# A change to a kernel

A Trainium2 kernel in raw Bass. Each change is traced through the code before it is run; then its result is given, and at the end why.

## The inputs

The reference program's inputs, by name, type and shape:

~~~text
x: float32 [1, 2048, 256]
ctx_1024: float32 [1, 1601, 256]
mask_BxSxS2_ik0: int32 [1, 2048, 1601]
g_xattn: float32 [2]
g_ffn: float32 [2]
L0_xattn_wq: float32 [256, 256]
L0_xattn_bq: float32 [256]
L0_xattn_wk: float32 [256, 256]
L0_xattn_bk: float32 [256]
L0_xattn_wv: float32 [256, 256]
L0_xattn_bv: float32 [256]
L0_xattn_wo: float32 [256, 256]
L0_xattn_bo: float32 [256]
L0_ffn_w1s: float32 [256, 1024]
L0_ffn_w2s: float32 [256, 1024]
L0_ffn_w3s: float32 [1024, 256]
L0_ffn_W1: float32 [8, 256, 1024]
L0_ffn_W2: float32 [8, 256, 1024]
L0_ffn_W3: float32 [8, 1024, 256]
L0_ffn_Wg: float32 [256, 8]
L1_xattn_wq: float32 [256, 256]
L1_xattn_bq: float32 [256]
L1_xattn_wk: float32 [256, 256]
L1_xattn_bk: float32 [256]
L1_xattn_wv: float32 [256, 256]
L1_xattn_bv: float32 [256]
L1_xattn_wo: float32 [256, 256]
L1_xattn_bo: float32 [256]
L1_ffn_W_gate_router: float32 [256, 8]
L1_ffn_expert_bias: float32 [8]
L1_ffn_Wg: float32 [8, 256, 192]
L1_ffn_Wu: float32 [8, 256, 192]
L1_ffn_Wd: float32 [8, 192, 256]
L1_ffn_Wg_s: float32 [256, 192]
L1_ffn_Wu_s: float32 [256, 192]
L1_ffn_Wd_s: float32 [192, 256]
~~~

## The kernel

This version passes the check below. Parts that the changes do not touch are left out, as marked.

~~~python
from contextlib import ExitStack
import concourse.bass as bass
from concourse import mybir
F32 = mybir.dt.float32
BF16 = mybir.dt.bfloat16
I32 = mybir.dt.int32
ALU = mybir.AluOpType
ACT = mybir.ActivationFunctionType
AX = mybir.AxisListType
P = 128
T = 2048
D = 256
S = 1601
H = 16
DK = D // H
DB = D // P
QT = T // P
KT = -(-S // P)
CH = 512
NC = T // CH
HALF = 1024
PART = 3
ROWS = 6 * DK
AUG = ROWS + PART
PIECES = [(0, 401), (401, 400), (801, 400), (1201, 400)]
# ... lines 26 to 28 left out
E = 8
RING = 3
assert sum(n for _, n in PIECES) == S
def keys_of(kt):
    return min(P, S - kt * P)
def wait(eng, sem, value, apart=False):
# ... lines 35 to 41 left out
class Scope:
# ... lines 43 to 45 left out
    def sb(self, name, shape, dt):
        return self.ctx.enter_context(self.nc.sbuf_tensor(f"{self.stage}_{name}", shape, dt))
    def ps(self, name, shape, dt):
        return self.ctx.enter_context(self.nc.psum_tensor(f"{self.stage}_{name}", shape, dt))
# ... lines 50 to 53 left out
def clear_semaphores(nc):
    numbers = sorted(set(Scope.used))
    Scope.used.clear()
    runs = []
    for n in numbers:
        if runs and runs[-1][1] == n:
            runs[-1][1] = n + 1
        else:
            runs.append([n, n + 1])
    with nc.Block() as block:
        @block.gpsimd
        def _(pool):
            for first, end in runs:
                pool.sem_clear(range(first, end))
def make_constants(nc, io, const):
    with ExitStack() as ctx:
        sc = Scope(nc, ctx, "const")
        filled, made, gates_in, gated = sc.sem("filled"), sc.sem("made"), sc.sem("gates_in"), sc.sem("gated")
        raw = sc.sb("raw_gates", [P, 4], F32)
        block = ctx.enter_context(nc.Block())
        @block.gpsimd
        def _(pool):
            pool.memset(const["ident"][:, :], 0.0).then_inc(filled, 1)
            pool.memset(const["ident_bf"][:, :], 0.0).then_inc(filled, 1)
            for n, m in enumerate((const["ident"], const["ident_bf"])):
                pool.wait_ge(filled, n + 1)
                pool.affine_select(out=m[:, :], in_=m[:, :], compare_op=ALU.not_equal, fill=1.0, base=0,
                                   pattern=[[-1, P]], channel_multiplier=1).then_inc(made, 1)
            pool.memset(const["ones"][:, :], 1.0).then_inc(filled, 1)
            pool.memset(const["zeros"][:, :], 0.0).then_inc(made, 1)
            pool.memset(const["earlier"][:, :], 1.0).then_inc(filled, 1)
            pool.wait_ge(filled, 4)
            pool.affine_select(out=const["earlier"][:, :], in_=const["earlier"][:, :], compare_op=ALU.is_gt, fill=0.0,
                               base=0, pattern=[[1, P]], channel_multiplier=-1).then_inc(made, 1)
            pool.wait_ge(made, 4)
            for n in range(const["number"].shape[1]):
                pool.memset(const["number"][:, n:n + 1], float(n)).then_inc(made, 1)
        @block.sync
        def _(sp):
            for n, g in enumerate(("g_xattn", "g_ffn")):
                sp.dma_start(raw[:, 2 * n:2 * n + 2],
                             io[g].rearrange("(a n) -> a n", a=1).broadcast_to([P, 2])).then_inc(gates_in, 16)
        @block.scalar
        def _(act):
            act.wait_ge(gates_in, 32)
            act.activation(const["gates"][:, :], raw[:, :], ACT.Tanh).then_inc(gated, 1)
# ... lines 100 to 106 stand in the diff
        b_nat = sc.sb("b_nat", [2 * DB * 2, P], F32)
        c_nat = sc.sb("c_nat", [P, KT, D], F32)
        c_t = sc.sb("c_t", [P, DB, S], F32)
        wk_t = sc.sb("wk_t", [P, 2, DB, D], F32)
        wv_t = sc.sb("wv_t", [P, DB, 2, D], F32)
        bv = sc.sb("bv", [P, 2, D], F32)
        k_full = sc.sb("k_full", [P, DB, S], F32)
        k_rest = sc.sb("k_rest", [P, DB, S], F32)
        k_part = sc.sb("k_part", [P, PART, DB, S], BF16)
        v_out = sc.sb("v_out", [P, VR, 2, D], F32)
        raw = sc.sb("raw", [P, 2, S], I32)
        tile_sum = sc.sb("tile_sum", [P, S], BF16)
        ones = sc.sb("ones", [P, 1], BF16)
        bank = [sc.ps(f"bank{n}", [P, CH], F32) for n in range(4)]
        w_in = [sc.sem(f"w_in_{w}") for w in order]
        b_in, bv_in = sc.sem("b_in"), sc.sem("bv_in")
        c_in = [sc.sem(f"c_in{n}") for n in range(LOADS)]
        turned, copied = sc.sem("turned"), sc.sem("copied")
        b_turned, b_copied = sc.sem("b_turned"), sc.sem("b_copied")
        c_turned, c_copied = sc.sem("c_turned"), sc.sem("c_copied")
        k_ready, k_copied = sc.sem("k_ready"), sc.sem("k_copied")
        v_ready, v_added = sc.sem("v_ready"), sc.sem("v_added")
        v_stored = [sc.sem(f"v_stored{n}") for n in range(VR)]
        split = sc.sem("split")
        k_stored = [sc.sem(f"k_stored{b}") for b in range(DB)]
        landed = [sc.sem("landed0"), sc.sem("landed1")]
# ... lines 133 to 138 stand in the diff
        def _(pool):
            pool.memset(ones[:, :], 1.0).then_inc(one_made, 1)
            pool.wait_ge(made, 1)
            pool.tensor_copy(tile_sum[:, :], mask_q[:, 0]).then_inc(merged, 1)
            for t in range(1, QT):
                pool.wait_ge(made, t + 1)
                pool.wait_ge(merged, t)
                pool.tensor_tensor(tile_sum[:, :], tile_sum[:, :], mask_q[:, t], ALU.add).then_inc(merged, 1)
        @block.sync
        def _(sp):
            def load_mask(t):
                if t >= 2:
                    sp.wait_ge(made, t - 1)
                sp.dma_start(raw[:, t % 2], io["mask_BxSxS2_ik0"][0, t * P:(t + 1) * P, :]).then_inc(landed[t % 2], 16)
            for n, name in enumerate(names):
                sp.dma_start(w_nat[:, n], io[name].rearrange("(b p) d -> p b d", p=P)).then_inc(w_in[n // 2], 16)
# ... lines 155 to 171 stand in the diff
                sp.wait_ge(k_stored[b], 16 * 2 * PART)
        @block.tensor
        def _(pe):
            def turn_weight(n):
                pe.wait_ge(w_in[n // 2], 32)
                if n >= 2:
                    pe.wait_ge(copied, n - 1)
                for db in range(DB):
                    for eb in range(DB):
                        last = pe.transpose(bank[n % 2][:, db * D + eb * P:db * D + (eb + 1) * P],
                                            w_nat[:, n, eb, db * P:(db + 1) * P], const["ident"][:, :])
                last.then_inc(turned, 1)
            for kt in range(KT):
                load = min(kt // per, LOADS - 1)
                pe.wait_ge(c_in[load], 16 if load < LOADS - 1 else 32)
                if kt >= 2:
                    pe.wait_ge(c_copied, kt - 1)
                kn = keys_of(kt)
                for db in range(DB):
                    last = pe.transpose(bank[2 + kt % 2][:, db * P:db * P + kn], c_nat[0:kn, kt, db * P:(db + 1) * P],
                                        const["ident"][0:kn, 0:kn])
                last.then_inc(c_turned, 1)
            pe.wait_ge(b_in, 64)
# ... lines 195 to 202 stand in the diff
                kn = keys_of(kt)
                for db in range(DB):
# ... lines 205 to 219 stand in the diff
            pe.wait_ge(one_made, 1)
            pe.wait_ge(b_copied, 1)
            pe.wait_ge(merged, QT)
            for kt in range(KT):
                kn = keys_of(kt)
                pe.matmul(unseen[0:kn, kt:kt + 1], tile_sum[:, kt * P:kt * P + kn], ones[:, :], start=True, stop=True)
        @block.scalar
        def _(act):
            for n in range(LOADS):
                a, b = n * per, min((n + 1) * per, KT - 1)
                act.dma_start(c_nat[:, a:b], io["ctx_1024"][0, a * P:b * P, :].rearrange("(t p) d -> p t d", p=P))\
                    .then_inc(c_in[n], 16)
            act.dma_start(c_nat[0:keys_of(KT - 1), KT - 1], io["ctx_1024"][0, (KT - 1) * P:S, :])\
                .then_inc(c_in[LOADS - 1], 16)
            for n, name in enumerate(["L0_xattn_bq", "L0_xattn_bk", "L1_xattn_bq", "L1_xattn_bk"]):
                act.dma_start(b_nat[DB * n:DB * n + DB, :], io[name].rearrange("(b p) -> b p", p=P)).then_inc(b_in, 16)
            for l in range(2):
                for dst, name in ((bv[:, l], f"L{l}_xattn_bv"), (const["bo"][:, l], f"L{l}_xattn_bo")):
# ... lines 238 to 244 stand in the diff
            act.activation(const["bqk"][:, :], unseen[:, 0:4 * DB], ACT.Copy).then_inc(b_copied, 1)
            for n in range(4):
                copy_weight(n)
            act.wait_ge(b_copied, 1)
            for n, (l, b, c) in enumerate(chunks):
                k0, kn = PIECES[c]
                act.wait_ge(k_ready, n + 1)
                if c == 0 and l == 1:
                    act.wait_ge(split, 5 * b + 2)
                act.activation(k_full[:, b, k0:k0 + kn], bank[n % 2][:, 0:kn], ACT.Identity,
                               bias=const["bqk"][:, (2 * l + 1) * DB + b:(2 * l + 1) * DB + b + 1]).then_inc(k_copied, 1)
            for n in range(4, NW):
                copy_weight(n)
        @block.vector
        def _(dve):
            def convert(t):
                dve.wait_ge(landed[t % 2], 16 * (t // 2 + 1))
                dve.tensor_scalar(mask_q[:, t], raw[:, t % 2], 0.0, NEG, ALU.is_equal, ALU.mult).then_inc(made, 1)
            for kt in range(KT):
                kn = keys_of(kt)
                dve.wait_ge(c_turned, kt + 1)
# ... lines 266 to 271 stand in the diff
                dve.wait_ge(v_ready, kt + 1)
                if kt >= VR:
# ... lines 274 to 287 stand in the diff
    dve.tensor_tensor(rest, full, parts[0], ALU.subtract).then_inc(split, 1)
    dve.wait_ge(split, base + 2)
    dve.tensor_copy(parts[1], rest).then_inc(split, 1)
    dve.wait_ge(split, base + 3)
    dve.tensor_tensor(rest, rest, parts[1], ALU.subtract).then_inc(split, 1)
    dve.wait_ge(split, base + 4)
    dve.tensor_copy(parts[2], rest).then_inc(split, 1)
class Keys:
    def __init__(self, first, size, pieces, late, maxima_at):
        self.first, self.S, self.pieces = first, size, pieces
        self.KT = -(-size // P)
        self.late = late
        self.maxima_at = maxima_at
        self.copy_at = late + 1
        self.sums_at = min(late + 2, self.KT - 1)
        assert sum(n for _, n in pieces) == size and self.KT % RING == 1
    def keys_of(self, kt):
        return min(P, self.S - kt * P)
    def slice(self, k0, size):
        return slice(k0, k0 + size) if isinstance(self.first, int) else bass.ds(self.first + k0, size)
FAR = 4096.0
def find_ends(dve, unseen, key, score, ends, numbered, scored):
    kl = keys_of(KT - 1)
    for n, far in enumerate((FAR, -FAR)):
        dve.memset(score[:, n, KT - 1:KT], far).then_inc(scored, 1)
        dve.tensor_scalar(score[:, n, 0:KT - 1], unseen[:, 0:KT - 1], NEG * (T - 0.5), far, ALU.is_lt, ALU.mult)\
            .then_inc(scored, 1)
    dve.wait_ge(scored, 4)
    for n, far in enumerate((FAR, -FAR)):
        dve.tensor_scalar(score[0:kl, n, KT - 1:KT], unseen[0:kl, KT - 1:KT], NEG * (T - 0.5), far, ALU.is_lt, ALU.mult)\
            .then_inc(scored, 1)
    dve.wait_ge(scored, 6)
    dve.wait_ge(numbered, 2)
    for n in range(2):
        dve.tensor_tensor(score[:, n], score[:, n], key[:, :], ALU.add).then_inc(scored, 1)
    dve.wait_ge(scored, 8)
    dve.tensor_reduce(ends[:, 0:1], score[:, 0], AX.X, ALU.min).then_inc(scored, 1)
    dve.tensor_reduce(ends[:, 1:2], score[:, 1], AX.X, ALU.max).then_inc(scored, 1)
def find_window(dve, turned, choice, window, ends_turned, stepped):
    first, last, start, fits, room = (choice[:, n:n + 1] for n in range(5))
    dve.wait_ge(ends_turned, 1)
    dve.tensor_reduce(first, turned[:, 0], AX.X, ALU.min).then_inc(stepped, 1)
    dve.tensor_reduce(last, turned[:, 1], AX.X, ALU.max).then_inc(stepped, 1)
# ... lines 331 to 339 left out
def prepare_mask(nc, const, keys, mask_all, mask_q, mask_k):
    with ExitStack() as ctx:
        sc = Scope(nc, ctx, f"mask{keys.KT}")
        KT = keys.KT
        FIRST = min(8, KT)
        turn = [sc.ps(f"turn{n}", [P, 2 * FIRST * P], BF16) for n in range(2)]
        cut, turned, copied = sc.sem("cut"), sc.sem("turned"), sc.sem("copied")
# ... lines 347 to 356 left out
        def _(pe):
            for t in range(QT):
                if not whole:
                    pe.wait_ge(cut, t + 1)
                if t >= 2:
                    pe.wait_ge(copied, len(runs) * (t - 1))
                for kt in range(KT):
                    kn = keys.keys_of(kt)
                    last = pe.transpose(turn[t % 2][0:kn, kt * P:(kt + 1) * P], mask_q[:, t, kt * P:kt * P + kn],
# ... lines 366 to 368 left out
        def _(act):
            for t in range(QT):
                act.wait_ge(turned, t + 1)
                src = turn[t % 2][:, :].rearrange("p (k q) -> p k q", q=P)
                for p, a, b in runs:
                    act.activation(mask_k[0:p, a:b, t * P:(t + 1) * P], src[0:p, a:b], ACT.Copy).then_inc(copied, 1)
def normalise(nc, const, stage, src, x_nt, x_n):
    with ExitStack() as ctx:
# ... lines 377 to 384 left out
        bank = [sc.ps(f"bank{n}", [P, CH], F32) for n in range(4)]
# ... lines 386 to 388 left out
        copied = [sc.sem("copied_dve"), sc.sem("copied_act")]
# ... lines 390 to 396 left out
        def copy_out(n, copy, eng):
            eng.wait_ge(turned, n + 1)
            copy(x_nt[:, :, 2 * n * P:2 * (n + 1) * P].rearrange("p b (t q) -> p t b q", t=2),
                 bank[n % 4][:, :].rearrange("p (t b q) -> p t b q", t=2, b=DB)).then_inc(copied[n % 2], 1)
# ... lines 401 to 426 left out
        def _(pe):
            for n in range(QT // 2):
                if n >= 4:
                    pe.wait_ge(copied[n % 2], (n - 4) // 2 + 1)
                for t in (2 * n, 2 * n + 1):
                    pe.wait_ge(scaled, t + 1)
                    for b in range(DB):
                        last = pe.transpose(bank[n % 4][:, ((t % 2) * DB + b) * P:((t % 2) * DB + b + 1) * P],
                                            x_n[:, t, b * P:(b + 1) * P], const["ident"][:, :])
                last.then_inc(turned, 1)
def project_queries(nc, const, scratch, l, x_nt, unseen=None, window=None):
    with ExitStack() as ctx:
# ... lines 439 to 441 left out
        part = sc.sb("part", [P, PART, DB, T], BF16)
        bias = sc.sb("bias", [P, DB], F32)
        bank = [sc.ps(f"bank{n}", [P, CH], F32) for n in range(4)]
        ready, added, split, stored = sc.sem("ready"), sc.sem("added"), sc.sem("split"), sc.sem("stored")
# ... lines 446 to 453 left out
        tiles = [(b, c) for b in range(DB) for c in range(NC)]
# ... lines 455 to 462 left out
        @block.tensor
        def _(pe):
            for n, (b, c) in enumerate(tiles):
                if n >= 4:
                    pe.wait_ge(added, n - 3)
                for db in range(DB):
                    last = pe.matmul(bank[n % 4][:, :], const["wq_t"][:, l, db, b * P:(b + 1) * P],
                                     x_nt[:, db, c * CH:(c + 1) * CH], start=(db == 0), stop=(db == DB - 1))
                last.then_inc(ready, 1)
            if unseen is not None:
                pe.wait_ge(scored, 10)
                for n in range(2):
                    last = pe.transpose(turned[:, n], ends[:, n:n + 1], const["ident"][:, :])
                last.then_inc(ends_turned, 1)
        @block.scalar
        def _(act):
            act.activation(bias[:, :], const["bqk"][:, 2 * l * DB:(2 * l + 1) * DB], ACT.Copy, scale=scale)\
                .then_inc(bias_ready, 1)
            act.wait_ge(bias_ready, 1)
            for n, (b, c) in enumerate(tiles):
                act.wait_ge(ready, n + 1)
                act.activation(full[:, b, c * CH:(c + 1) * CH], bank[n % 4][:, :], ACT.Identity, bias=bias[:, b:b + 1],
                               scale=scale).then_inc(added, 1)
        @block.vector
        def _(dve):
            if unseen is not None:
                find_ends(dve, unseen, key, score, ends, numbered, scored)
            for n, (b, c) in enumerate(halves):
                at = slice(c * CH, (c + 2) * CH)
                dve.wait_ge(added, 2 * (n + 1))
                split_parts(dve, full[:, b, at], rest[:, b, at], [part[:, k, b, at] for k in range(PART)], split, 5 * n)
            if unseen is not None:
                find_window(dve, turned, choice, window, ends_turned, stepped)
        @block.sync
        def _(sp):
            for n, (b, c) in enumerate(halves):
                at = slice(c * CH, (c + 2) * CH)
                for k in range(PART):
                    sp.wait_ge(split, 5 * n + (1, 3, 5)[k])
                    sp.dma_start(scratch["q"][k, b * P:(b + 1) * P, at], part[:, k, b, at]).then_inc(stored, 16)
            sp.wait_ge(stored, 16 * len(halves) * PART)
def attend(nc, const, scratch, l, keys, attn, row_max, mask_q=None, mask_k=None):
# ... lines 505 to 510 stand in the diff
        q_st = sc.sb("q_st", [AUG, RING, T], BF16)
        values = sc.sb("values", [P, KT, D], F32)
        v_st = sc.sb("v_st", [P, RING, KT, VW], F32)
        probs = sc.sb("probs", [P, RING, T], F32)
        piece_max = sc.sb("piece_max", [P, RING, QT, NP], F32)
        junk = sc.sb("junk", [P, RING, PIECES[0][1]], BF16)
        m_rest = sc.sb("m_rest", [QT, P], F32)
        m_part = sc.sb("m_part", [QT, RING, PART, P], BF16)
        o_sb = sc.sb("o_sb", [P, CH], F32)
        inv_sum = sc.sb("inv_sum", [P, RING, NC, NC], F32)
        s_bank = [sc.ps(f"s_bank{n}", [P, HALF], F32) for n in range(2)]
        p_bank = [sc.ps(f"p_bank{n}", [P, CH], F32) for n in range(RING)]
        o_bank = sc.ps("o_bank", [P, CH], F32)
        stack_in = [sc.sem(f"stack_in{n}") for n in range(RING)]
        values_in = sc.sem("values_in")
        cleared = sc.sem("cleared")
        tail_zero = sc.sem("tail_zero")
        fixed = sc.sem("fixed")
        v_ready = sc.sem("v_ready")
        entry_ready = sc.sem("entry_ready")
        entry_done = sc.sem("entry_done")
        max_ready = sc.sem("max_ready")
        max_split = sc.sem("max_split")
        max_in = sc.sem("max_in")
        score_ready = sc.sem("score_ready")
        exp_done = sc.sem("exp_done")
        pv_done = sc.sem("pv_done")
        o_copied = sc.sem("o_copied")
        inverted = sc.sem("inverted")
        block = ctx.enter_context(nc.Block())
        LOADS = 9
        GROUPS_K = [(0, 3), (3, 2), (5, 1)]
        GROUPS_Q = [(0, 0), (1, 0), (2, 0), (3, 1), (4, 1), (5, 2)]
        PER = QT * NP
        cuts = [PER * s // KT for s in range(KT + 1)]
        ENTRIES = PER + 2
        assert ENTRIES % RING == 0
        def entries(mx, tail, fresh):
            steps, n = [], 0
            for s in range(KT):
                now = list(range(cuts[s], cuts[s + 1])) if mx else []
                if fresh and s == keys.maxima_at[0]:
                    now.insert(keys.maxima_at[1] if mx else 0, "maxima")
                now += ["sums"] * (s == keys.sums_at and tail)
                steps.append([(what, n + k) for k, what in enumerate(now)])
# ... lines 556 to 564 left out
            return p_bank[ring_of(i, n)]
        def iterations(eng, body):
            def once(i):
                body(i, i % RING, i < H, i >= 2, 1 <= i <= H)
            for i in range(4):
                once(i)
            with eng.Fori(4, H - RING + 1, RING) as j:
                for u in range(RING):
                    body(j + u, (4 + u) % RING, True, True, True)
            for i in range(H, H + 2):
                once(i)
        def score_step(i, slot, s, tail, fresh):
            if s < LATE:
                return (i - 2, (slot - 2) % RING, KT - LATE + s) if tail else None
            return (i - 1, (slot - 1) % RING, s - LATE) if fresh and s < KT else None
        def pv_step(i, slot, s, tail, fresh):
            if s <= LATE:
                return (i - 2, (slot - 2) % RING, KT - LATE + s - 1) if tail else None
            return (i - 1, (slot - 1) % RING, s - 1 - LATE) if fresh else None
        @block.sync
        def _(sp):
            def load(h, slot):
                ch = bass.ds(h * DK, DK)
                for g, n in GROUPS_K:
                    sp.dma_start(k_st[g * DK:(g + n) * DK, slot], scratch["k"][l, 0:n, ch, keys.slice(0, S)]).then_inc(stack_in[slot], 16)
                for g, n in GROUPS_Q:
                    sp.dma_start(q_st[g * DK:(g + 1) * DK, slot], scratch["q"][n, ch, :]).then_inc(stack_in[slot], 16)
            load(0, 0)
            for kt in range(KT):
                if kt == KT - 1 and tail_rows < P:
                    sp.wait_ge(tail_zero, 1)
                sp.dma_start(values[0:keys_of(kt), kt], scratch["v"][l, keys.slice(kt * P, keys_of(kt)), :])\
                    .then_inc(values_in, 16)
            def body(i, slot, mx, tail, fresh):
                if fresh:
                    wait(sp, max_split, i * 3)
                    prev = (slot - 1) % RING
                    for n in range(PART):
                        sp.dma_start(q_st[ROWS + n:ROWS + n + 1, prev].rearrange("a (t q) -> a t q", q=P),
                                     m_part[:, prev, n, :]).then_inc(max_in, 16)
                if not isinstance(i, int) or i + 1 < H:
                    if tail:
                        wait(sp, score_ready, (i - 1) * (2 * KT), apart=True)
# ... lines 608 to 630 stand in the diff
                pool.memset(values[:, KT - 1], 0.0).then_inc(tail_zero, 1)
                pool.wait_ge(tail_zero, 1)
            pool.memset(k_st[ROWS:AUG, :, :], 1.0).then_inc(fixed, 1)
            pool.wait_ge(fixed, 1)
            pool.memset(v_st[:, :, :, DK:DK + 1], 1.0).then_inc(fixed, 1)
            pool.memset(v_st[:, :, :, DK + 1:VW], 0.0).then_inc(fixed, 1)
            pool.wait_ge(values_in, 16 * KT)
            def body(i, slot, mx, tail, fresh):
                if mx:
                    if not isinstance(i, int) or i >= RING:
                        wait(pool, pv_done, (i - 2) * KT, apart=True)
                    pool.tensor_copy(v_st[:, slot, :, 0:DK], values[:, :, bass.ds(i * DK, DK)]).then_inc(v_ready, 1)
            iterations(pool, body)
        @block.tensor
        def _(pe):
            pe.wait_ge(fixed, 3)
            def entry(i, slot, what, n):
                wait(pe, entry_done, entries_before(i) + (n - RING + 1))
                bank = bank_of(i, n)
                if what == "maxima":
                    wait(pe, max_ready, i)
                    last = pe.transpose(bank[0:QT, 0:P], row_max[:, (slot - 1) % RING, :], const["ident"][:, :])
                elif what == "sums":
                    wait(pe, o_copied, i - 1)
                    for b in range(NC):
                        last = pe.transpose(bank[:, b * P:(b + 1) * P], o_sb[:, b * P:(b + 1) * P],
                                            const["ident"][:, :])
                else:
                    t, c = divmod(what, NP)
                    k0, kn = PIECES[c]
                    last = pe.matmul(bank[:, 0:kn], q_st[0:ROWS, slot, t * P:(t + 1) * P],
                                     k_st[0:ROWS, slot, k0:k0 + kn], start=True, stop=True)
                last.then_inc(entry_ready, 1)
            def scores(h, hs, kt, half):
                kn = keys_of(kt)
                if not isinstance(h, int) or 2 * (KT * h + kt) + half >= 2:
                    wait(pe, exp_done, h * (2 * KT) + (2 * kt + half - 1))
                for c in range(2):
                    q0 = half * HALF + c * CH
                    out = s_bank[half][0:kn, c * CH:(c + 1) * CH]
                    last = pe.matmul(out, k_st[:, hs, kt * P:kt * P + kn], q_st[:, hs, q0:q0 + CH],
                                     start=True, stop=not masked)
                    if masked:
                        last = pe.matmul(out, const["ident_bf"][0:kn, 0:kn], mask_k[0:kn, kt, q0:q0 + CH],
                                         start=False, stop=True)
                last.then_inc(score_ready, 1)
            def times_values(h, hs, kt):
                kn = keys_of(kt)
# ... lines 679 to 683 left out
                for c in range(NC):
                    last = pe.matmul(o_bank[c * VW:(c + 1) * VW, :], v_st[0:kn, hs, kt, :],
                                     probs[0:kn, (kt + hs) % RING, c * CH:(c + 1) * CH],
                                     start=(kt == 0), stop=(kt == KT - 1), tile_position=(0, c * VW))
                last.then_inc(pv_done, 1)
            def body(i, slot, mx, tail, fresh):
# ... lines 690 to 692 left out
                for s in range(KT):
                    now, before = score_step(i, slot, s, tail, fresh), pv_step(i, slot, s, tail, fresh)
                    if now and now[2] == 0:
                        wait(pe, max_in, i * (16 * PART))
# ... lines 697 to 712 left out
        def _(act):
            def body(i, slot, mx, tail, fresh):
                sums_at = number_of_sums(not isinstance(i, int) or i <= H, True, True)
                for s in range(KT):
# ... lines 717 to 722 left out
                    if now:
                        h, hs, kt = now
                        kn = keys_of(kt)
                        if not isinstance(h, int) or KT * h + kt >= RING:
                            wait(act, pv_done, h * KT + (kt - 2))
                        for half in range(2):
                            wait(act, score_ready, h * (2 * KT) + (2 * kt + half + 1))
                            act.activation(probs[0:kn, (kt + hs) % RING, half * HALF:(half + 1) * HALF],
                                           s_bank[half][0:kn, :], ACT.Exp).then_inc(exp_done, 1)
            iterations(act, body)
        @block.vector
        def _(dve):
            def piece(i, slot, what, n):
                t, c = divmod(what, NP)
                k0, kn = PIECES[c]
                dst = piece_max[:, slot, t, c:c + 1]
                wait(dve, entry_ready, entries_before(i) + (n + 1), apart=masked)
                if masked:
                    dve.tensor_tensor_reduce(junk[:, ring_of(i, n), 0:kn], bank_of(i, n)[:, 0:kn],
                                             mask_q[:, t, k0:k0 + kn], 1.0, -3.0e38, ALU.add, ALU.max, dst)\
                        .then_inc(entry_done, 1)
                else:
                    dve.tensor_reduce(dst, bank_of(i, n)[:, 0:kn], AX.X, ALU.max).then_inc(entry_done, 1)
# ... lines 746 to 782 left out
def attend_masked(nc, const, scratch, everything, attn, row_max, mask_all, window):
# ... lines 784 to 786 left out
    with nc.If(fits == 1):
        enter_branch(nc)
        with ExitStack() as masks:
# ... lines 790 to 793 left out
            attend(nc, const, scratch, 0, keys, attn, row_max, mask_q, mask_k)
    with nc.Else():
        enter_branch(nc)
        with ExitStack() as masks:
# ... lines 798 to 800 left out
            attend(nc, const, scratch, 0, everything, attn, row_max, mask_all, mask_k)
    clear_semaphores(nc)
def project_out(nc, const, l, attn, row_max, x_src, x_dst):
    with ExitStack() as ctx:
# ... lines 805 to 813 left out
        copied = sc.sem("copied")
# ... lines 815 to 826 left out
        def _(pe):
            def turn(n):
                if n >= 4:
                    pe.wait_ge(copied, n - 3)
# ... lines 831 to 836 left out
            for n in range(QT // 2):
                if n + 1 < QT // 2:
                    turn(n + 1)
                pe.wait_ge(copied, n + 1)
                for t in (2 * n, 2 * n + 1):
                    if t >= 4:
                        pe.wait_ge(with_bias, t - 3)
                    for b in range(DB):
                        last = pe.matmul(y_bank[t % 4][:, :], a_t[:, b, t * P:(t + 1) * P], const["wo_t"][:, l, b],
# ... lines 846 to 848 left out
        def _(act):
            for n in range(QT // 2):
                act.wait_ge(turned, n + 1)
                act.activation(a_t[:, :, 2 * n * P:2 * (n + 1) * P].rearrange("p b (t q) -> p t b q", t=2),
                               t_bank[n % 4][:, :].rearrange("p (t b q) -> p t b q", t=2, b=DB), ACT.Copy)\
                    .then_inc(copied, 1)
# ... lines 855 to 874 left out
class Moe:
    def __init__(self, l):
        self.l = l
        self.F, self.FW = (1024, 128) if l == 0 else (192, 96)
        self.FT = self.F // self.FW
        self.HW = min(CH, self.F)
        self.HV = self.F // self.HW
        self.K = l + 1
        self.NS = (self.K * T + E * (P - 1)) // P
        self.pre = f"L{l}_ffn_"
        self.up = [("w1s", "W1"), ("w2s", "W2")] if l == 0 else [("Wg_s", "Wg"), ("Wu_s", "Wu")]
        self.down = ("w3s", "W3") if l == 0 else ("Wd_s", "Wd")
        self.router = "Wg" if l == 0 else "W_gate_router"
        self.func = ACT.Gelu if l == 0 else ACT.Silu
def route_and_share(nc, io, const, scratch, m, x_nt, x_n, acc, place, weight, slot_expert, resident=None):
    l, F, FW, FT, NS, K = m.l, m.F, m.FW, m.FT, m.NS, m.K
    with ExitStack() as ctx:
# ... lines 892 to 904 left out
        count = sc.sb("count", [P, E], F32)
# ... lines 906 to 912 left out
        passed = sc.sb("passed", [P, NS, E], F32)
        expert = sc.sb("expert", [P, NS], F32)
# ... lines 915 to 930 left out
        tiles = [(c, f) for c in range(NC) for f in range(FT)]
# ... lines 932 to 949 left out
        def _(pool):
            pool.wait_ge(placed, K)
            for k in range(K):
                for t in range(QT):
                    pool.indirect_dma_start(scratch["sorted"][l][:, :],
# ... lines 955 to 958 left out
        def _(pe):
# ... lines 960 to 966 left out
            for c in range(NC):
                for f in range(FT):
                    n = c * FT + f
                    for which, bank, read in ((0, a_bank, activated), (1, b_bank, hid_ready)):
                        if n >= 2:
                            pe.wait_ge(read, n - 1)
                        for b in range(DB):
                            last = pe.matmul(bank[n % 2][0:FW, :], w_up[:, which, b, f * FW:(f + 1) * FW],
# ... lines 975 to 992 left out
        def _(act):
            act.wait_ge(logits_ready, 1)
            act.activation(scores[:, :, :], r_bank[:, :, :], ACT.Copy if l == 0 else ACT.Sigmoid).then_inc(logits_act, 1)
            for n, (c, f) in enumerate(tiles):
# ... lines 997 to 1001 left out
        def _(dve):
# ... lines 1003 to 1038 left out
            def place_tokens():
# ... lines 1040 to 1043 left out
                while d < QT:
                    dst = sums[:, now]
                    then(dve.tensor_copy(dst[:, 0:d], src[:, 0:d]))
                    then(dve.tensor_tensor(dst[:, d:QT], src[:, d:QT], src[:, 0:QT - d], ALU.add))
                    src, now, d = dst, 1 - now, 2 * d
                then(dve.tensor_scalar(count[:, :], src[:, QT - 1], 1.0 / P, None, ALU.mult))
                then(dve.tensor_tensor(over[:, :, :], count[:, :].unsqueeze(2).to_broadcast([P, E, QT]),
# ... lines 1051 to 1053 left out
                while d < E:
                    dst = ends[:, k]
                    then(dve.tensor_copy(dst[:, 0:d], end[:, 0:d]))
                    then(dve.tensor_tensor(dst[:, d:E], end[:, d:E], end[:, 0:E - d], ALU.add))
                    end, k, d = dst, 1 - k, 2 * d
# ... lines 1059 to 1067 left out
                then(dve.tensor_tensor(passed[:, :, :], end.unsqueeze(1).to_broadcast([P, NS, E]),
                                       number[:, 0:NS].unsqueeze(2).to_broadcast([P, NS, E]), ALU.is_le))
# ... lines 1070 to 1087 left out
def run_slots(nc, io, const, scratch, m, slot_expert):
    l, F, FW, FT, HW, HV, NS = m.l, m.F, m.FW, m.FT, m.HW, m.HV, m.NS
    HB = -(-FT * P // CH)
    PB = FT // HB
    with ExitStack() as ctx:
# ... lines 1093 to 1117 left out
        assert NS % 2 == 1
        first = lambda s, n=1: isinstance(s, int) and s < n
        def steps(eng, body):
            for s in range(3):
                body(s, s % 2, True, s > 0)
            with eng.Fori(3, NS - 1, 2) as j:
                for u in range(2):
                    body(j + u, (3 + u) % 2, True, True)
            body(NS, NS % 2, False, True)
        @block.sync
        def _(sp):
            def expert_of(s):
                return bass.ds(sp.value_load(slot_expert[0:1, bass.ds(s, 1)], min_val=0, max_val=E - 1), 1)
            def load_rows(s, slot):
                sp.dma_start(rows[:, slot], scratch["sorted"][l][bass.ds(s * P, P), :]).then_inc(rows_in[slot], 16)
# ... lines 1133 to 1140 left out
            def store(s, slot):
                sp.dma_start(scratch["back"][l][bass.ds(s * P, P), :], y_sb[:, slot]).then_inc(y_stored[slot], 16)
# ... lines 1143 to 1156 left out
            with sp.Fori(3, NS - 1, 2) as j:
                for u in range(2):
                    body(j + u, (3 + u) % 2)
            for s in range(NS - 3, NS):
                wait(sp, y_copied, s + 1)
                store(s, s % 2)
                if s == NS - 3:
                    load_down(NS - 1, (NS - 1) % 2)
            for n in range(2):
                sp.wait_ge(y_stored[n], 16 * ((NS + 1 - n) // 2))
        @block.tensor
        def _(pe):
# ... lines 1169 to 1176 left out
            def go_up(s, slot, half):
                k = half if HV == 2 else slot
                for which, bank, used, ready in ((0, a_bank, activated, gate_ready), (1, b_bank, hid_ready, up_ready)):
                    if not (first(s) or (HV == 1 and first(s, 2))):
                        wait(pe, used, s * HV + (half - 1))
                    for b in range(DB):
                        last = pe.matmul(bank[k][:, 0:HW], x_t[:, slot, b],
# ... lines 1184 to 1205 left out
            def body(s, slot, up, down):
                if up:
# ... lines 1208 to 1210 left out
                    if not (isinstance(s, int) and s == NS - 1):
# ... lines 1212 to 1223 left out
            with pe.Fori(3, NS - 3, 2) as j:
                for u in range(2):
                    body(j + u, (3 + u) % 2, True, True)
            for s in range(NS - 2, NS):
                body(s, s % 2, True, True)
            body(NS, NS % 2, False, True)
# ... lines 1230 to 1242 left out
        def _(act):
# ... lines 1244 to 1251 left out
            def body(s, slot, up, down):
                if up:
                    gate(s, slot, 0)
                    if not (isinstance(s, int) and s == NS - 1):
# ... lines 1256 to 1263 left out
            with act.Fori(3, NS - 3, 2) as j:
                for u in range(2):
                    body(j + u, (3 + u) % 2, True, True)
            for s in range(NS - 2, NS):
                body(s, s % 2, True, True)
            body(NS, NS % 2, False, True)
# ... lines 1270 to 1294 left out
def run_resident_slots(nc, const, scratch, m, slot_expert, resident):
    l, F, FW, FT, NS = m.l, m.F, m.FW, m.FT, m.NS
    HEAD, GROUP = 3, 3
    with ExitStack() as ctx:
        sc = Scope(nc, ctx, f"slots{l}")
        rows = sc.sb("rows", [P, NS, D], F32)
# ... lines 1301 to 1305 left out
        y = sc.sb("y", [P, NS, D], F32)
# ... lines 1307 to 1313 left out
        assert NS % 2 == 1 and NS % GROUP == 0
        def steps(eng, body):
            for s in range(3):
                body(s, s % 2)
            with eng.Fori(3, NS - 3, 2) as j:
                for u in range(2):
                    body(j + u, (3 + u) % 2)
            for s in range(NS - 2, NS + 2):
                body(s, s % 2)
        def is_slot(s):
            return not isinstance(s, int) or 0 <= s < NS
# ... lines 1325 to 1327 left out
        def _(sp):
            tiles = scratch["sorted"][l].rearrange("(t p) d -> p t d", p=P)
            sp.dma_start(rows[:, 0:HEAD], tiles[:, 0:HEAD]).then_inc(head_in, 16)
            for a in range(HEAD, NS, 12):
                b = min(NS, a + 12)
                sp.dma_start(rows[:, a:b], tiles[:, a:b]).then_inc(rest_in, 16)
            with sp.Fori(0, NS - GROUP + 1, GROUP) as j:
                wait(sp, y_copied, j + GROUP, apart=True)
                sp.dma_start(scratch["back"][l][bass.ds(j * P, GROUP * P), :].rearrange("(t p) d -> p t d", p=P),
                             y[:, bass.ds(j, GROUP)]).then_inc(y_stored, 16)
            sp.wait_ge(y_stored, 16 * (NS // GROUP))
        @block.gpsimd
        def _(pool):
# ... lines 1341 to 1347 left out
            pool.wait_ge(rest_in, 16 * -(-(NS - HEAD) // 12))
            with pool.Fori(3, NS - 1, 2) as j:
# ... lines 1350 to 1439 left out
def collect(nc, const, scratch, m, acc, place, weight, x_src, x_dst):
    l, K = m.l, m.K
    with ExitStack() as ctx:
# ... lines 1443 to 1449 left out
        def _(pool):
            for t in range(QT):
                for k in range(K):
                    pool.indirect_dma_start(back[:, k, t], None, scratch["back"][l][:, :],
# ... lines 1454 to 1479 left out
def flamingo_kernel(nc, io, out):
    Scope.used.clear()
    scratch = {
        "k": nc.dram_tensor("k_parts", [2, PART, D, S], BF16, kind="Internal").ap(),
        "q": nc.dram_tensor("q_parts", [PART, D, T], BF16, kind="Internal").ap(),
        "v": nc.dram_tensor("v_rows", [2, S, D], F32, kind="Internal").ap(),
        "sorted": [nc.dram_tensor(f"sorted{l}", [Moe(l).NS * P, D], F32, kind="Internal").ap() for l in range(2)],
        "back": [nc.dram_tensor(f"back{l}", [Moe(l).NS * P, D], F32, kind="Internal").ap() for l in range(2)],
# ... lines 1488 to 1490 left out
    with ExitStack() as ctx:
        sc = Scope(nc, ctx, "keep")
        const = {
            "ident": sc.sb("ident", [P, P], F32), "ident_bf": sc.sb("ident_bf", [P, P], BF16),
            "number": sc.sb("number", [P, Moe(1).NS], F32),
            "ones": sc.sb("ones", [P, P], F32), "zeros": sc.sb("zeros", [P, D], F32),
            "earlier": sc.sb("earlier", [P, P], F32),
# ... lines 1498 to 1500 left out
            "wq_t": sc.sb("wq_t", [P, 2, DB, D], F32), "wo_t": sc.sb("wo_t", [P, 2, DB, D], F32),
# ... lines 1502 to 1505 left out
        everything = Keys(0, S, PIECES, 4, (1, 2))
        for l in range(2):
            if l:
                clear_semaphores(nc)
            with ExitStack() as part:
                layer = Scope(nc, part, f"keep_a{l}")
# ... lines 1512 to 1514 left out
                with ExitStack() as queries:
                    keep = Scope(nc, queries, f"keep_q{l}")
                    if l == 0:
                        unseen = keep.ps("unseen", [P, CH], F32)
                        prepare_context(nc, io, const, scratch, mask_all, unseen)
                    x_nt, x_n = keep.sb("x_nt", [P, DB, T], F32), keep.sb("x_n", [P, QT, D], F32)
                    normalise(nc, const, f"norm_q{l}", x_of[2 * l], x_nt, x_n)
                    project_queries(nc, const, scratch, l, x_nt, unseen, window)
                attn = layer.sb("attn", [P, QT, D], F32)
                row_max = layer.sb("row_max", [P, RING, QT], F32)
                if l == 0:
                    attend_masked(nc, const, scratch, everything, attn, row_max, mask_all, window)
                else:
                    attend(nc, const, scratch, l, everything, attn, row_max)
                project_out(nc, const, l, attn, row_max, x_of[2 * l], x_of[2 * l + 1])
            with ExitStack() as part:
                keep = Scope(nc, part, f"keep_f{l}")
                m = Moe(l)
                acc = keep.sb("acc", [P, QT, D], F32)
                place, weight = keep.sb("place", [P, m.K, QT], I32), keep.sb("weight", [P, m.K, QT], F32)
                slot_expert = keep.sb("slot_expert", [P, m.NS], I32)
# ... lines 1536 to 1539 left out
                with ExitStack() as rows:
# ... lines 1541 to 1543 left out
                    route_and_share(nc, io, const, scratch, m, x_nt, x_n, acc, place, weight, slot_expert, resident)
                if resident:
                    run_resident_slots(nc, const, scratch, m, slot_expert, resident)
                else:
                    run_slots(nc, io, const, scratch, m, slot_expert)
                collect(nc, const, scratch, m, acc, place, weight, x_of[2 * l + 1], x_of[2 * l + 2])
# ... lines 1550 to 1554 left out
def kernel(**inputs):
# ... lines 1556 to 1561 left out
    for name in _INS:
        a = _np.ascontiguousarray(inputs[name])
        arrays[f"in_{name}_dram"] = a
        io[name] = nc.dram_tensor(f"in_{name}_dram", a.shape, _mybir.dt.from_np(a.dtype), kind="ExternalInput").ap()
    (shape, dtype), = _OUTS
    out = nc.dram_tensor("out_0_dram", shape, _mybir.dt.from_np(_np.dtype(dtype)), kind="ExternalOutput").ap()
# ... lines 1568 to 1570 left out
~~~

## The check

Each version is built for the chip and then run in the instruction-level simulator with its race detector on. The run must end, and the outputs must be finite and agree with the reference within bounds. A version can fail by a data race, a semaphore race, a deadlock, NaN or inf, wrong values, a read of memory that it has not written, or a refusal by the build. The simulator fills memory that was never written with NaN and refuses most reads of bytes that still belong to an earlier tile.

## Change 1, to the kernel above

~~~diff
--- before.py
+++ after.py
@@ -100,7 +100,7 @@
 def prepare_context(nc, io, const, scratch, mask_q, unseen):
     with ExitStack() as ctx:
         sc = Scope(nc, ctx, "ctx")
-        order = "vkqo"
+        order = "kvqo"
         names = [f"L{l}_xattn_w{w}" for w in order for l in range(2)]
         NW, LOADS, VR = len(names), 4, 4
         w_nat = sc.sb("w_nat", [P, NW, DB, D], F32)
@@ -133,6 +133,7 @@
         made, merged, one_made = sc.sem("made"), sc.sem("merged"), sc.sem("one_made")
         block = ctx.enter_context(nc.Block())
         units = [(l, b) for l in range(2) for b in range(DB)]
+        AHEAD = 3
         chunks = [(l, b, c) for l, b in units for c in range(len(PIECES))]
         per = -(-(KT - 1) // LOADS)
         @block.gpsimd
@@ -155,17 +156,19 @@
                 if n == 3:
                     load_mask(0)
                     load_mask(1)
+            for n, (l, b) in enumerate(units):
+                for t in range(2 + AHEAD * n, 2 + AHEAD * (n + 1)):
+                    load_mask(t)
+                for part in range(PART):
+                    sp.wait_ge(split, 5 * n + (1, 3, 5)[part])
+                    sp.dma_start(scratch["k"][l, part, b * P:(b + 1) * P, :], k_part[:, part, b]).then_inc(k_stored[b], 16)
             for kt in range(KT):
                 kn = keys_of(kt)
                 sp.wait_ge(v_added, kt + 1)
                 sp.dma_start(scratch["v"][:, kt * P:kt * P + kn, :].rearrange("l p d -> p l d"), v_out[0:kn, kt % VR])\
                     .then_inc(v_stored[kt % VR], 16)
-                load_mask(kt + 2)
-            load_mask(QT - 1)
-            for n, (l, b) in enumerate(units):
-                for part in range(PART):
-                    sp.wait_ge(split, 5 * n + (1, 3, 5)[part])
-                    sp.dma_start(scratch["k"][l, part, b * P:(b + 1) * P, :], k_part[:, part, b]).then_inc(k_stored[b], 16)
+                if 2 + AHEAD * len(units) + kt < QT:
+                    load_mask(2 + AHEAD * len(units) + kt)
             for n in range(VR):
                 sp.wait_ge(v_stored[n], 16 * len(range(n, KT, VR)))
             for b in range(DB):
@@ -195,8 +198,16 @@
             pe.transpose(unseen[:, 0:4 * DB], b_nat[:, :], const["ident"][0:4 * DB, 0:4 * DB]).then_inc(b_turned, 1)
             for n in range(4):
                 turn_weight(n)
-            pe.wait_ge(copied, 2)
+            pe.wait_ge(copied, 4)
             pe.wait_ge(c_copied, KT)
+            for n, (l, b, c) in enumerate(chunks):
+                if n >= 2:
+                    pe.wait_ge(k_copied, n - 1)
+                k0, kn = PIECES[c]
+                for db in range(DB):
+                    last = pe.matmul(bank[n % 2][:, 0:kn], wk_t[:, l, db, b * P:(b + 1) * P], c_t[:, db, k0:k0 + kn],
+                                     start=(db == 0), stop=(db == DB - 1))
+                last.then_inc(k_ready, 1)
             for kt in range(KT):
                 if kt >= 2:
                     pe.wait_ge(v_added, kt - 1)
@@ -205,15 +216,6 @@
                     last = pe.matmul(bank[2 + kt % 2][0:kn, :], c_t[:, db, kt * P:kt * P + kn],
                                      wv_t[:, db].rearrange("p l d -> p (l d)"), start=(db == 0), stop=(db == DB - 1))
                 last.then_inc(v_ready, 1)
-            pe.wait_ge(copied, 4)
-            for n, (l, b, c) in enumerate(chunks):
-                if n >= 2:
-                    pe.wait_ge(k_copied, n - 1)
-                k0, kn = PIECES[c]
-                for db in range(DB):
-                    last = pe.matmul(bank[n % 2][:, 0:kn], wk_t[:, l, db, b * P:(b + 1) * P], c_t[:, db, k0:k0 + kn],
-                                     start=(db == 0), stop=(db == DB - 1))
-                last.then_inc(k_ready, 1)
             pe.wait_ge(k_copied, len(chunks))
             for n in range(4, NW):
                 turn_weight(n)
@@ -238,7 +240,7 @@
                     act.dma_start(dst, io[name].rearrange("(a n) -> a n", a=1).broadcast_to([P, D])).then_inc(bv_in, 16)
             def copy_weight(n):
                 w, l = divmod(n, 2)
-                dst = (wv_t[:, :, l], wk_t[:, l], const["wq_t"][:, l], const["wo_t"][:, l])[w]
+                dst = (wk_t[:, l], wv_t[:, :, l], const["wq_t"][:, l], const["wo_t"][:, l])[w]
                 act.wait_ge(turned, n + 1)
                 act.activation(dst, bank[n % 2][:, :].rearrange("p (b d) -> p b d", b=DB), ACT.Copy).then_inc(copied, 1)
             act.wait_ge(b_turned, 1)
@@ -266,6 +268,13 @@
                 dve.tensor_copy(c_t[:, :, kt * P:kt * P + kn],
                                 bank[2 + kt % 2][:, 0:DB * P].rearrange("p (b k) -> p b k", b=DB)[:, :, 0:kn])\
                     .then_inc(c_copied, 1)
+            for n, (l, b) in enumerate(units):
+                for t in range(AHEAD * n, AHEAD * (n + 1)):
+                    convert(t)
+                dve.wait_ge(k_copied, len(PIECES) * (n + 1))
+                if l:
+                    dve.wait_ge(k_stored[b], 16 * PART)
+                split_parts(dve, k_full[:, b], k_rest[:, b], [k_part[:, part, b] for part in range(PART)], split, 5 * n)
             dve.wait_ge(bv_in, 64)
             for kt in range(KT):
                 kn = keys_of(kt)
@@ -274,14 +283,8 @@
                     dve.wait_ge(v_stored[kt % VR], 16 * (kt // VR))
                 dve.tensor_tensor(v_out[0:kn, kt % VR].rearrange("p l d -> p (l d)"), bank[2 + kt % 2][0:kn, :],
                                   bv[0:kn].rearrange("p l d -> p (l d)"), ALU.add).then_inc(v_added, 1)
-                convert(kt)
-            for t in range(KT, QT):
-                convert(t)
-            for n, (l, b) in enumerate(units):
-                dve.wait_ge(k_copied, len(PIECES) * (n + 1))
-                if l:
-                    dve.wait_ge(k_stored[b], 16 * PART)
-                split_parts(dve, k_full[:, b], k_rest[:, b], [k_part[:, part, b] for part in range(PART)], split, 5 * n)
+                if AHEAD * len(units) + kt < QT:
+                    convert(AHEAD * len(units) + kt)
 def split_parts(dve, full, rest, parts, split, base):
     dve.tensor_copy(parts[0], full).then_inc(split, 1)
     dve.wait_ge(split, base + 1)
@@ -505,6 +508,7 @@
     masked = mask_q is not None
     S, KT, LATE, PIECES, NP, keys_of = keys.S, keys.KT, keys.late, keys.pieces, len(keys.pieces), keys.keys_of
     tail_rows = S - (KT - 1) * P
+    NS = Moe(l).NS
     with ExitStack() as ctx:
         sc = Scope(nc, ctx, f"attend{l}_{KT}")
         k_st = sc.sb("k_st", [AUG, RING, S], BF16)
@@ -608,23 +612,18 @@
                     load(i + 1, (slot + 1) % RING)
             def loop_body(i, slot, mx, tail, fresh):
                 body(i, slot, mx, tail, fresh)
+            clears = [(t, min(8, NS - t)) for t in range(0, NS, 8)]
             for i in range(4):
                 body(i, i % RING, True, i >= 2, i >= 1)
-            clears = 0
-            for tiles in scratch["sorted"] if l == 0 else []:
-                count = tiles.shape[0] // P
-                for t in range(0, count, 8):
-                    n = min(8, count - t)
-                    sp.dma_start(tiles[t * P:(t + n) * P, :].rearrange("(t p) d -> p t d", p=P),
+                for t, n in clears[2 * i:2 * i + 2]:
+                    sp.dma_start(scratch["sorted"][l][t * P:(t + n) * P, :].rearrange("(t p) d -> p t d", p=P),
                                  const["zeros"][:, :].unsqueeze(1).to_broadcast([P, n, D])).then_inc(cleared, 16)
-                    clears += 1
             with sp.Fori(4, H - RING, RING) as j:
                 for u in range(RING):
                     body(j + u, (4 + u) % RING, True, True, True)
             for i in range(H - RING, H + 1):
                 body(i, i % RING, True, True, True)
-            if clears:
-                sp.wait_ge(cleared, 16 * clears)
+            sp.wait_ge(cleared, 16 * len(clears))
         @block.gpsimd
         def _(pool):
             if tail_rows < P:
~~~

### Trace

1. The diff, hunk by hunk.
 - `order = "kvqo"`: the order of the weight loads, of `w_in` and of turns.
 - `AHEAD = 3`: a new constant.
 - SP queue: K part stores and mask loads move ahead of the V stores (`split`, `made`, `landed`, `k_stored`, `v_stored`).
 - PE: the first wait becomes `copied` 4; K matmuls (banks 0, 1) run before V matmuls (banks 2, 3).
 - The later `copied` 4 wait and the old K block go.
 - ACT `copy_weight`: the destination tuple is swapped.
 - DVE: converts and K splits move ahead of the V adds.
 - `attend`: `NS = Moe(l).NS`; zero-clears of `scratch["sorted"]` become per layer and spread over `i` 0..3 (`cleared`).

2. Weight order. `names` gives n = 0, 1 to wk, 2, 3 to wv, 4, 5 to wq, 6, 7 to wo. `divmod(n, 2)` picks w = 0 for k, and the tuple starts `(wk_t[:, l], wv_t[:, :, l], ...`. Both are [P, DB, D] views, matching the rearranged bank. `w_in[n // 2]` goes by index on both sides, with two DMAs each and a wait of 32. Biases are named separately. Order and tuple agree.

3. PE before K. Could K or V read weights that are not yet copied? K reads `wk_t` (copies 1, 2) and V reads `wv_t` (copies 3, 4). The single `pe.wait_ge(copied, 4)` stands before both, so the removed later wait is covered. The same wait frees banks 0 and 1 from the weight turns, and `c_copied` KT = 13 frees banks 2 and 3 and fills `c_t`.

4. K banks. Chunk 0 uses bank 0 and chunk 1 bank 1. Chunk 2 waits `k_copied` 1, meaning ACT has read bank 0. Chunk 15 waits 14, which covers chunk 13 in bank 1. V trips 0 and 1 write banks 2 and 3 while ACT may still read 0 and 1; those are other banks, so the Trainium skill's collision rule on bank × quadrant is not met. V trip 2 waits `v_added` 1, and V trip 12 waits 11. After V, `pe.wait_ge(k_copied, len(chunks))` still stands before `turn_weight(4)` reuses bank 0. No unordered PSUM access appears.

5. Mask load and convert counts. Loads 0 and 1 come early. Units give 2–4, 5–7, 8–10 and 11–13. The V loop gives 14 at kt 0 and 15 at kt 1, since `2 + 12 + kt < 16`. Converts: units give 0–2, 3–5, 6–8, 9–11, and the V loop gives 12, 13, 14, 15 at kt 0..3. Each is 16 in ascending order, so `made` after `convert(t)` is t + 1 as Pool's `made, t + 1` expects, and `landed[t % 2]` rises 16 per load as `16 * (t // 2 + 1)` expects.

6. Can `raw` be overwritten or the landing count mixed? `load_mask(t)` waits `made` >= t - 1, which is the completion of `convert(t - 2)`, the last reader of slot t % 2. That convert itself waited for its load, so only one DMA per `landed` semaphore is in flight. This meets the Trainium skill's warning about two DMAs sharing one semaphore.

7. Is there a cycle between SP and DVE?
 - Unit 0: SP loads 2, 3, 4 on `made` 1, 2, 3; DVE converts 0, 1, 2 need loads 0, 1, 2. Load 4 waits for convert 2, which needs only load 2. SP then waits `split` 1, 3, 5, and DVE gets there once `k_copied` is 4.
 - Unit 1: SP load 5 waits `made` 4; convert 3 needs load 3, already issued. Convert 5 needs load 5, and load 7 needs convert 5. Both advance.
 - Unit 2: load 8 follows `split` 10 and `made` 7; convert 8 needs load 8. DVE then waits `k_stored[0]` 48, which SP issued in unit 0.
 - Unit 3: loads 11, 12, 13 need `made` 10, 11, 12; converts 9–11 need loads 9–11. `k_stored[1]` 48 came from unit 1.
 - V loop: kt 0 on SP waits `v_added` 1, then load 14 waits `made` 13, and DVE does convert 12 straight after its first add. Convert 14 at kt 2 needs load 14; convert 15 at kt 3 needs load 15, which SP issues at kt 1 on `made` 14.
 Every wait is met by something earlier.

8. ACT against DVE. ACT's chunk 8 (l = 1, b = 0, c = 0) waits `split` 2 and chunk 12 waits `split` 7. Those need units 0 and 1 on DVE, which need `k_copied` 4 and 8, reached by chunks 3 and 7. DVE no longer performs V adds first, and PE does not need V for K. The value base + 2 is the subtract, the last reader of `full`, so overwriting `k_full[b]` is safe.

9. `k_part` and `k_rest`. For unit 2, `k_stored[0]` >= 48 is all three of unit 0's DMAs, and unit 2's DMAs start only after `split` 11, which follows that wait. The value 48 therefore cannot be mixed. `k_rest[0]`'s last reader in unit 0 gives `split` 5, and DVE's wait for `split` 6 in unit 1 covers it before unit 2. Final waits of 96 each stay.

10. `v_out`. At kt 4 DVE waits `v_stored[0]` 16; SP's store at kt 0 follows `v_added` 1, and SP's possible stall on load 14 ends with convert 12. `bv_in` 64 still precedes the adds. `unseen` column sums wait `merged` 16, reached after convert 15 at kt 3, with no need of PE's later work.

11. Clears in `attend`. Layer 0: NS = (2048 + 1016) // 128 = 23, clears (0, 8), (8, 8), (16, 7). Layer 1: 5112 // 128 = 39, five clears, the last (32, 7). Slices `[2 * i:2 * i + 2]` for i 0..3 take up to eight, so 3 and 5 are all issued. The tensor has NS * P rows, so there is no overrun, and the source and destination shapes are those used before.

12. Is a sorted tensor left unwritten or raced? Layer 1's rows were formerly zeroed in layer 0; now `attend` runs with l = 1 and zeroes `sorted[1]` before `route_and_share` of layer 1 scatters. The printed scatter goes to `scratch["sorted"][l]`, so layer 0 does not touch `sorted[1]`. Both branches of `attend_masked` pass l = 0 and both clear `sorted[0]`. `const["zeros"]` lives in the outermost scope and is written once in the printed lines.

13. `cleared` increments 16 per DMA, with only one wait, on the full total 48 or 80, before the block ends. It carries no partial meaning. It is a `Scope` semaphore, so it is in the list of `clear_semaphores`, which runs between layers. `Moe` is looked up at call time, so its later definition is harmless. No SBUF is added.

14. Weighing. No step leaves a fault open. The riskiest new access is SP's mask load interleaved with K stores, where overwrite or a cycle could arise; `sp.wait_ge(made, t - 1)` closes the overwrite, and the count in step 7 closes the cycle. The forecast is that the version passes.

Verdict before the run: it passes the check (chance of passing: 92 in 100).

### Result

The version passed the check.

## Why change 1 passed

A near version failed with a data race:

~~~text
PsumBankConflict: PSUM bank conflict (core 0): Activation READ(ctx_bank0) and the earlier PE WRITE(ctx_bank0) both use PSUM bank 1, partitions 0-31, and nothing orders them: the earlier instruction is PE instruction #45 and engine Activation is only synchronized with PE instructions through #39.
Prior Instruction I-355 :  PE Matmult out=[dt.float32@ctx_bank0_set:[[512, 128], [1, 401]]] in=[dt.float32@ctx_c_t_set+1601:[[3202, 128], [1, 401]], dt.float32@ctx_wk_t_set+256:[[1024, 128], [1, 128]]] start_tensor_calc=False stop_tensor_calc=True tile_size=(128, 128) tile_position=(0, 0)  update:S[ctx_k_ready]++1
[cut]
~~~

From that version to this one:

~~~diff
--- before.py
+++ after.py
@@ -199,5 +199,5 @@
             for n in range(4):
                 turn_weight(n)
-            pe.wait_ge(copied, 2)
+            pe.wait_ge(copied, 4)
             pe.wait_ge(c_copied, KT)
             for n, (l, b, c) in enumerate(chunks):
@@ -209,5 +209,4 @@
                                      start=(db == 0), stop=(db == DB - 1))
                 last.then_inc(k_ready, 1)
-            pe.wait_ge(copied, 4)
             for kt in range(KT):
                 if kt >= 2:
~~~

The easiest place to break was PSUM banks 0 and 1. The weight turns use them through `bank[n % 2]`, and the K chunks now follow those turns directly, also in `bank[n % 2]`. `pe.wait_ge(copied, 4)`, now ahead of the K loop, makes all four `copy_weight` reads finish before chunk 0 writes.

The near version had `pe.wait_ge(copied, 2)` there and put the wait for 4 after the K loop. Its message names a PE matmul writing `ctx_bank0`, 401 columns wide, that updates `ctx_k_ready`: the last matmul of chunk 0. Counting PE instructions from one gives 26 context transposes, one bias transpose and four per weight turn, so #39 ends turn 2 and #45 is that matmul. An Activation read synchronized only through #39 is therefore `copy_weight(2)`, which waits for `turned` 3. Two copies say nothing about the third.

In the kernel before the change, V in banks 2 and 3 ran after the wait for 2, and the wait for 4 stood just before K. The ordering rule comes from the code and the message; the Trainium skill's PSUM page likewise forbids two engines in one bank and quadrant at once.

The mask and store reordering holds by `sp.wait_ge(made, t - 1)` and the per-unit counts.

The trace in hindsight. The forecast was right. Step 3 decided it: it saw that the one `copied` 4 wait covers both the weights and the reuse of banks 0 and 1, which is what the near version lacked. Step 14 ranked the mask loads as riskier, though the bank reuse was the nearer danger. Step 13's statement that `cleared` is on the list of `clear_semaphores` rests on the left-out body of `Scope`. The pass settles in the simulator the doubts about an SP and DVE cycle, the overwrite of `raw`, and the layer 1 clears; it shows nothing about a chip.

To carry over. When a block of matmuls is moved up to follow transposes that used the same PSUM banks, count which copy-out each bank's first new write must wait for, separately from which copies fill its operands.
